# A change to a kernel

A Trainium2 kernel in raw Bass. Each change is traced through the code before it is run; then its result is given, and at the end why.

## The inputs

From the reference program:

~~~python
kernel_name = 'mk_gnn_ffn_d4_gnn_r32_0ce687'
~~~

The reference program's inputs, by name, type and shape:

~~~text
x: float32 [3125, 256]
src: int32 [53125]
dst: int32 [53125]
edge_type_8: int32 [53125]
edge_weight: float32 [53125]
node_type_4: int32 [3125]
L0_gnn_W: float32 [256, 256]
L0_gnn_b: float32 [256]
L0_ffn_gate_w: float32 [256, 16]
L0_ffn_gate_b: float32 [16]
L0_ffn_w1: float32 [16, 256, 512]
L0_ffn_b1: float32 [16, 512]
L0_ffn_w2: float32 [16, 512, 256]
L0_ffn_b2: float32 [16, 256]
L0_ffn_gamma: float32 [256]
L0_ffn_beta: float32 [256]
L1_gnn_W: float32 [256, 256]
L1_gnn_b: float32 [256]
L1_gnn_W1: float32 [256, 256]
L1_gnn_b1: float32 [256]
L1_gnn_W2: float32 [256, 256]
L1_gnn_b2: float32 [256]
L1_ffn_Wg: float32 [256, 8]
L1_ffn_bg: float32 [8]
L1_ffn_bias: float32 [8]
L1_ffn_W1: float32 [8, 256, 512]
L1_ffn_b1: float32 [8, 512]
L1_ffn_W2: float32 [8, 512, 256]
L1_ffn_b2: float32 [8, 256]
L2_gnn_Wk: float32 [4, 256, 256]
L2_gnn_bk: float32 [4, 256]
L2_gnn_Wq: float32 [4, 256, 256]
L2_gnn_bq: float32 [4, 256]
L2_gnn_Wv: float32 [4, 256, 256]
L2_gnn_bv: float32 [4, 256]
L2_gnn_Wa: float32 [4, 256, 256]
L2_gnn_ba: float32 [4, 256]
L2_gnn_rel_att: float32 [8, 8, 32, 32]
L2_gnn_rel_msg: float32 [8, 8, 32, 32]
L2_gnn_rel_pri: float32 [8, 8]
L2_gnn_skip: float32 [4]
L2_ffn_Wr: float32 [256, 8]
L2_ffn_br: float32 [8]
L2_ffn_W1: float32 [8, 256, 256]
L2_ffn_b1: float32 [8, 256]
L2_ffn_g1: float32 [8, 256]
L2_ffn_be1: float32 [8, 256]
L2_ffn_m1: float32 [8, 256]
L2_ffn_v1: float32 [8, 256]
L2_ffn_W2: float32 [8, 256, 256]
L2_ffn_b2: float32 [8, 256]
L2_ffn_g2: float32 [8, 256]
L2_ffn_be2: float32 [8, 256]
L2_ffn_m2: float32 [8, 256]
L2_ffn_v2: float32 [8, 256]
L2_ffn_Wo: float32 [8, 256, 256]
L2_ffn_bo: float32 [8, 256]
L3_gnn_W0: float32 [256, 256]
L3_gnn_as0: float32 [4, 64]
L3_gnn_ad0: float32 [4, 64]
L3_gnn_b0: float32 [256]
L3_gnn_W1: float32 [256, 256]
L3_gnn_as1: float32 [4, 64]
L3_gnn_ad1: float32 [4, 64]
L3_gnn_b1: float32 [256]
L3_gnn_W2: float32 [256, 256]
L3_gnn_as2: float32 [1, 256]
L3_gnn_ad2: float32 [1, 256]
L3_gnn_b2: float32 [256]
L3_ffn_W_gat: float32 [256, 16]
L3_ffn_att_src: float32 [4, 4]
L3_ffn_att_dst: float32 [4, 4]
L3_ffn_b_gat: float32 [16]
L3_ffn_ln_gamma: float32 [16]
L3_ffn_ln_beta: float32 [16]
L3_ffn_W1: float32 [4, 256, 512]
L3_ffn_b1: float32 [4, 512]
L3_ffn_W2: float32 [4, 512, 256]
L3_ffn_b2: float32 [4, 256]
L3_ffn_edge_index: int32 [2, 32768]
~~~

## The kernel

This version passes the check below. Parts that the changes do not touch are left out, as marked.

~~~python
from contextlib import ExitStack
import numpy as np
import concourse.bass as bass
from concourse import mybir
P = 128
N = 3125
D = 256
TILES = (N + P - 1) // P
NP = TILES * P
LAST = N - (TILES - 1) * P
KC = D // P
CHUNK = 512
# ... lines 13 to 15 left out
I32 = mybir.dt.int32
ALU = mybir.AluOpType
ACT = mybir.ActivationFunctionType
AX = mybir.AxisListType.X
LN_EPS = 1e-5
class Chain:
    def __init__(self, eng, sem, base=0):
        self.eng, self.sem, self.n = eng, sem, base
# ... lines 24 to 27 left out
    def mark(self, instruction):
        instruction.then_inc(self.sem, 1)
        self.n = self.n + 1
    def settle(self):
        self.eng.wait_ge(self.sem, self.n)
class Semaphores:
    MOST = 100
    def __init__(self):
        self.held, self.stack, self.kept = [], ExitStack(), ExitStack()
    def take(self, nc, ctx, stage, begins=True):
        if begins and len(self.held) > self.MOST:
            self.clear(nc)
        def sem(name, pool_dma=False):
            if pool_dma:
                return self.kept.enter_context(nc.semaphore(f"{stage}_{name}"))
            self.held.append(self.stack.enter_context(nc.semaphore(f"{stage}_{name}")))
            return self.held[-1]
# ... lines 45 to 49 left out
            def _(sp):
                at = 0
                for n in range(1, len(held) + 1):
                    if n == len(held) or held[n] != held[n - 1] + 1:
                        sp.sem_clear(range(held[at], held[n - 1] + 1))
                        at = n
# ... lines 56 to 60 left out
        self.nc, self.dram = nc, dram
        sb = lambda name, shape, dt=F32: ctx.enter_context(nc.sbuf_tensor(name, shape, dt))
# ... lines 63 to 67 left out
        self.ident = sb("identity", [P, P])
# ... lines 69 to 73 left out
def tools(nc, ctx, stage):
    sb = lambda name, shape, dt=F32: ctx.enter_context(nc.sbuf_tensor(f"{stage}_{name}", shape, dt))
    ps = lambda name, shape, dt=F32: ctx.enter_context(nc.psum_tensor(f"{stage}_{name}", shape, dt))
    sem = SEMAPHORES.take(nc, ctx, stage)
    return sb, ps, sem
def load_nodes(nc, st, stage, x):
    with ExitStack() as ctx:
        sb, ps, sem = tools(nc, ctx, stage)
# ... lines 82 to 84 left out
            def _(dve):
                nc.vector.memset(st.x[:, TILES - 1, :], 0.0).then_inc(cleared, 1)
                nc.vector.memset(st.ones_row[:, :], 1.0).then_inc(cleared, 1)
            @block.sync
            def _(sp):
                full = N - LAST
                sp.dma_start(st.x[:, 0:TILES - 1, :], x[0:full, :].rearrange("(t p) f -> p t f", p=P)).then_inc(loaded, 16)
                sp.wait_ge(cleared, 2)
                sp.dma_start(st.x[0:LAST, TILES - 1, :], x[full:N, :]).then_inc(loaded, 16)
                sp.wait_ge(loaded, 32)
            @block.gpsimd
            def _(pool):
                nc.gpsimd.memset(st.ident[:, :], 0.0).then_inc(ident_ready, 1)
                pool.wait_ge(ident_ready, 1)
                nc.gpsimd.affine_select(out=st.ident[:, :], in_=st.ident[:, :], compare_op=ALU.not_equal, fill=1.0,
                                        base=0, pattern=[[-1, P]], channel_multiplier=1).then_inc(ident_ready, 1)
                pool.wait_ge(ident_ready, 2)
def store_nodes(nc, st, stage, out):
    with ExitStack() as ctx:
        sb, ps, sem = tools(nc, ctx, stage)
        stored = sem("stored")
        with nc.Block() as block:
            @block.sync
            def _(sp):
                full = N - LAST
                sp.dma_start(out[0:full, :].rearrange("(t p) f -> p t f", p=P), st.x[:, 0:TILES - 1, :]).then_inc(stored, 16)
                sp.dma_start(out[full:N, :], st.x[0:LAST, TILES - 1, :]).then_inc(stored, 16)
                sp.wait_ge(stored, 32)
def norm_nodes(nc, st, stage, src, dst, transpose, scale=None):
    with ExitStack() as ctx:
        sb, ps, sem = tools(nc, ctx, stage)
# ... lines 116 to 119 left out
        turned = ps("turned", [P, 4, 4, P])
        chain, normed, transposed, copied = sem("chain"), sem("normed"), sem("transposed"), sem("copied")
# ... lines 122 to 166 left out
        sb, ps, sem = tools(nc, ctx, stage)
        turned = ps("turned", [P, 4, 4, P])
# ... lines 169 to 179 left out
            def _(act):
                for t in range(0, TILES, 2):
                    act.wait_ge(transposed, t + 1)
                    nc.scalar.copy(st.aT[:, :, t * P:(t + 1) * P], turned[:, t % 4, 0:KC, :]).then_inc(copied_by_act, 1)
            @block.vector
            def _(dve):
                for t in range(1, TILES, 2):
                    dve.wait_ge(transposed, t + 1)
                    nc.vector.tensor_copy(st.aT[:, :, t * P:(t + 1) * P], turned[:, t % 4, 0:KC, :]).then_inc(copied_by_dve, 1)
def linear_nodes(nc, st, stage, weight, bias, width, finish):
    with ExitStack() as ctx:
        sb, ps, sem = tools(nc, ctx, stage)
        w = sb("weight", [P, KC, width])
        b = sb("bias", [1, width]) if bias is not None else None
        acc = ps("acc", [P, 4, CHUNK])
        loaded, chain, multiplied, finished = sem("loaded"), sem("chain"), sem("multiplied"), sem("finished")
        extra = finish.prepare(nc, ctx, stage) if hasattr(finish, "prepare") else None
        with nc.Block() as block:
            @block.sync
            def _(sp):
                sp.dma_start(w[:, :, :], weight.rearrange("(c p) m -> p c m", p=P)).then_inc(loaded, 16)
                if b is not None:
                    sp.dma_start(b[0:1, :], bias.rearrange("(o m) -> o m", o=1)).then_inc(loaded, 16)
            @block.tensor
            def _(pe):
                pe.wait_ge(loaded, 16 if b is None else 32)
                for t in range(TILES):
                    if t >= 4:
                        pe.wait_ge(finished, t - 3)
                    for c in range(KC):
                        last = nc.tensor.matmul(acc[:, t % 4, 0:width], st.aT[:, c, t * P:(t + 1) * P], w[:, c, :],
                                                start=(c == 0), stop=(b is None and c == KC - 1))
                    if b is not None:
                        last = nc.tensor.matmul(acc[:, t % 4, 0:width], st.ones_row[0:1, 0:P], b[0:1, :],
                                                start=False, stop=True)
                    last.then_inc(multiplied, 1)
            @block.vector
            def _(dve):
                link = Chain(dve, chain)
                for t in range(TILES):
                    dve.wait_ge(multiplied, t + 1)
                    finish(nc, link, t, acc[:, t % 4, 0:width], extra).then_inc(finished, 1)
def route_top2(nc, link, v, experts, logits, gates):
    shape = [P, TILES, experts]
    wide = lambda a: a.unsqueeze(2).to_broadcast(shape)
    top1, top2, m, hot1, hot2, work, rank = v
    link(nc.vector.tensor_reduce(top1[:, :], logits[:, :, :], AX, ALU.max))
    source, top = logits, top1
    for hot in (hot1, hot2):
# ... lines 229 to 238 left out
class Experts:
    def __init__(self, experts, hidden, router, router_bias, layers, w_out, b_out, top2, func, norms=None, router_bias2=None):
        self.experts, self.hidden, self.router, self.router_bias = experts, hidden, router, router_bias
        self.layers, self.w_out, self.b_out, self.top2, self.func = layers, w_out, b_out, top2, func
        self.norms, self.router_bias2 = norms, router_bias2
def gate_nodes(nc, st, stage, ex, gates, given=None):
    E = ex.experts
    with ExitStack() as ctx:
        sb, ps, sem = tools(nc, ctx, stage)
# ... lines 248 to 252 left out
        v += [sb(n, [P, TILES, E]) for n in ("hot1", "hot2", "work", "rank")]
        ranks = sb("ranks", [P, E], I32)
        acc = ps("acc", [P, 512])
        acc3 = acc[:, 0:TILES * E].rearrange("p (t e) -> p t e", e=E)
        loaded, chain, multiplied, ranked, shifted, exped = (
            sem(n) for n in ("loaded", "chain", "multiplied", "ranked", "shifted", "exped"))
        biases = [] if given is not None else [ex.router_bias] + ([ex.router_bias2] if ex.router_bias2 is not None else [])
        with nc.Block() as block:
            @block.sync
            def _(sp):
                if given is not None:
                    return
                sp.dma_start(w[:, :, :], ex.router.rearrange("(c p) m -> p c m", p=P)).then_inc(loaded, 16)
                for k, bias in enumerate(biases):
                    sp.dma_start(b[0:1, k, :], bias.rearrange("(o m) -> o m", o=1)).then_inc(loaded, 16)
            @block.gpsimd
            def _(pool):
                nc.gpsimd.iota(ranks[:, :], pattern=[[-1, E]], base=E, channel_multiplier=0).then_inc(ranked, 1)
            @block.tensor
            def _(pe):
# ... lines 273 to 275 left out
                for t in range(TILES):
# ... lines 277 to 279 left out
                    for k in range(len(biases)):
                        last = nc.tensor.matmul(acc3[:, t, :], st.ones_row[0:1, 0:P], b[0:1, k, :],
                                                start=False, stop=(k == len(biases) - 1))
                last.then_inc(multiplied, 1)
            @block.scalar
            def _(act):
                act.wait_ge(shifted, 1)
                if ex.top2:
                    nc.scalar.activation(v[1][:, :], v[1][:, :], ACT.Exp).then_inc(exped, 1)
                else:
                    nc.scalar.activation(g[:, :, :], g[:, :, :], ACT.Exp).then_inc(exped, 1)
            @block.vector
            def _(dve):
                link = Chain(dve, chain)
                wide = lambda a: a.unsqueeze(2).to_broadcast([P, TILES, E])
                top1, top2, m, hot1, hot2, work, rank = v
                dve.wait_ge(ranked, 1)
                link(nc.vector.tensor_copy(rank[:, :, :], ranks[:, :].unsqueeze(1).to_broadcast([P, TILES, E])))
                if given is None:
                    dve.wait_ge(multiplied, 1)
                link(nc.vector.tensor_copy(logits[:, :, :], acc3 if given is None else given[:, :, :]))
# ... lines 301 to 312 stand in the diff
                    dve.wait_ge(exped, 1)
                    link(nc.vector.tensor_reduce(m[:, :], g[:, :, :], AX, ALU.add))
                    link(nc.vector.reciprocal(m[:, :], m[:, :]))
                    link(nc.vector.tensor_tensor(gates[:, :, :].rearrange("p e t -> p t e"), g[:, :, :], wide(m[:, :]), ALU.mult))
def mix_experts(nc, st, stage, ex, gates, acc):
    E, H = ex.experts, ex.hidden
    HC = H // P
    L = len(ex.layers)
    with ExitStack() as ctx:
        sb, ps, sem = tools(nc, ctx, stage)
        w_first = sb("w_first", [P, 2, KC, H])
        w_mid = sb("w_mid", [P, 2, HC, H]) if L == 2 else None
        w_last = sb("w_last", [P, 2, HC, D])
        b_hidden = sb("b_hidden", [P, 2, L, HC])
        bn = sb("bn", [P, L, 5, E, HC]) if ex.norms else None
        scale_all = sb("scale_all", [P, L, E, HC]) if ex.norms else None
# ... lines 329 to 331 left out
        b_last = sb("b_last", [E, D])
        gatesT = sb("gates_transposed", [E, NP])
        gate_now = sb("gate_now", [P, 2, TILES])
        hidden = sb("hidden", [P, 2, HC, CHUNK])
        hidden2 = sb("hidden2", [P, 2, HC, CHUNK]) if L == 2 else None
        pre = ps("pre", [P, 4, CHUNK])
        post = ps("post", [P, 4, CHUNK])
        loads = 2 + L + (1 if L == 2 else 0)
        weights_loaded = [sem(f"weights_loaded{k}") for k in range(2)]
        bias_loaded, pre_ready, pre_used, post_ready, post_used, chain, act_chain, turned, gate_copied, bn_ready = (
            sem(n) for n in ("bias_loaded", "pre_ready", "pre_used", "post_ready", "post_used", "chain",
# ... lines 343 to 345 left out
        with nc.Block() as block:
            @block.sync
            def _(sp):
                sp.dma_start(b_last[:, :], ex.b_out).then_inc(bias_loaded, 16)
# ... lines 350 to 353 left out
                with sp.Fori(0, E // 2) as i:
                    for k in range(2):
                        sp.wait_ge(post_ready, (i * 2 + k) * TILES + 1)
                        e = i * 2 + k
                        one = lambda a: a[bass.ds(e, 1)]
                        sp.dma_start(w_first[:, k, :, :], one(ex.layers[0][0]).rearrange("o (c p) h -> p (o c) h", p=P)).then_inc(weights_loaded[k], 16)
                        sp.dma_start(w_last[:, k, :, :], one(ex.w_out).rearrange("o (p j) d -> p (o j) d", p=P)).then_inc(weights_loaded[k], 16)
                        for l in range(L):
                            sp.dma_start(b_hidden[:, k, l, :], one(ex.layers[l][1]).rearrange("o (p j) -> p (o j)", p=P)).then_inc(weights_loaded[k], 16)
                        if L == 2:
                            sp.dma_start(w_mid[:, k, :, :], one(ex.layers[1][0]).rearrange("o (p j) h -> p (o j) h", p=P)).then_inc(weights_loaded[k], 16)
            @block.tensor
            def _(pe):
                for t in range(TILES):
                    if t >= 4:
                        pe.wait_ge(post_used, t - 3)
                    nc.tensor.transpose(post[0:E, t % 4, 0:P], gates[:, :, t], st.ident[:, :]).then_inc(turned, 1)
                pe.wait_ge(bias_loaded, 16)
                pe.wait_ge(post_used, TILES)
                for t in range(TILES):
                    if t >= 4:
                        pe.wait_ge(post_used, TILES + t - 3)
                    nc.tensor.matmul(post[:, t % 4, 0:D], gatesT[:, t * P:(t + 1) * P], b_last[:, :],
                                     start=True, stop=True).then_inc(post_ready, 1)
                pe.wait_ge(post_used, 2 * TILES)
                pre_per, post_per = L * HC * NC, TILES
                with pe.Fori(0, E // 2) as i:
                    for k in range(2):
# ... lines 382 to 384 left out
                        for q, (at, n) in enumerate(CHUNKS):
                            for l in range(L):
# ... lines 387 to 390 left out
                                for j in range(HC):
                                    pe.wait_ge(pre_used, e * pre_per + n_pre + 1)
                                    C = KC if l == 0 else HC
                                    for c in range(C):
                                        last = nc.tensor.matmul(pre[:, n_pre % 4, 0:n], w[:, k, c, j:H:HC], src(c),
                                                                start=(c == 0), stop=(c == C - 1))
                                    last.then_inc(pre_ready, 1)
# ... lines 398 to 400 left out
                            for t in range(at // P, (at + n) // P):
                                pe.wait_ge(post_used, e * post_per + 2 * TILES + (t - 3 if t >= 4 else 0))
                                o = t * P - at
                                for j in range(HC):
                                    last = nc.tensor.matmul(post[:, t % 4, 0:D], top[:, q % 2, j, o:o + P], w_last[:, k, j, :],
# ... lines 406 to 473 left out
        sb, ps, sem = tools(nc, ctx, stage)
        g, b = sb("gamma", [P, D]), sb("beta", [P, D])
        stats, moments, rstd = sb("stats", [P, TILES, 6]), sb("moments", [P, TILES, 2]), sb("rstd", [P, TILES])
        loaded, chain, moments_ready, rooted = sem("loaded"), sem("chain"), sem("moments_ready"), sem("rooted")
        with nc.Block() as block:
            @block.sync
            def _(sp):
                sp.dma_start(g[:, :], gamma.partition_broadcast(P)).then_inc(loaded, 16)
                sp.dma_start(b[:, :], beta.partition_broadcast(P)).then_inc(loaded, 16)
            @block.scalar
            def _(act):
                act.wait_ge(moments_ready, 1)
                nc.scalar.activation(rstd[:, :], rstd[:, :], ACT.Sqrt).then_inc(rooted, 1)
# ... lines 487 to 518 left out
        sb, ps, sem = tools(nc, ctx, stage)
# ... lines 520 to 547 left out
        loaded, chain, consts, iotas = sem("loaded"), sem("chain"), sem("consts"), sem("iotas")
# ... lines 549 to 558 left out
        tick = sem("tick")
# ... lines 560 to 711 left out
def build_masks(nc, st, stage, table, mask):
    view = table[0:NP * NP, :].rearrange("(c p d) o -> p c (d o)", p=P, d=NP)
    with ExitStack() as ctx:
        sb, ps, sem = tools(nc, ctx, stage)
# ... lines 716 to 718 left out
        turned = ps("turned", [P, 4, 512])
        loaded = [sem(f"loaded{k}") for k in range(3)]
        stored = [sem(f"stored{k}") for k in range(2)]
        transposed, compared, diagonal, const = sem("transposed"), sem("compared"), sem("diagonal"), sem("const")
        groups = [(c, min(4, TILES - c)) for c in range(0, TILES, 4)]
        G = len(groups)
# ... lines 725 to 768 left out
        sb, ps, sem = tools(nc, ctx, stage)
        positive = sb("positive", [P, TILES])
        chain, floored, rooted = sem("chain"), sem("floored"), sem("rooted")
# ... lines 772 to 784 left out
            def _(act):
                act.wait_ge(floored, 2)
                for a in (st.deg_in, st.deg_weight):
                    nc.scalar.activation(a[:, :], a[:, :], ACT.Sqrt).then_inc(rooted, 1)
# ... lines 789 to 791 left out
        sb, ps, sem = tools(nc, ctx, stage)
        block_in = sb("block_in", [P, 3, TILES, P])
        acc = ps("acc", [P, 2, 512])
        loaded = [sem(f"loaded{k}") for k in range(3)]
        multiplied, finished, chain = sem("multiplied"), sem("finished"), sem("chain")
# ... lines 797 to 841 left out
    def __init__(self, dst, own, factor, bias):
        self.dst, self.own, self.factor, self.bias = dst, own, factor, bias
# ... lines 844 to 857 left out
        sb, ps, sem = tools(nc, ctx, stage)
        squares = sb("squares", [P, TILES, D])
        length = sb("length", [P, TILES])
        chain, summed, rooted = sem("chain"), sem("summed"), sem("rooted")
# ... lines 862 to 874 left out
            def _(act):
                act.wait_ge(summed, 1)
                nc.scalar.activation(length[:, :], length[:, :], ACT.Sqrt).then_inc(rooted, 1)
# ... lines 878 to 897 left out
        flat = st.b_flat[:, 0:TILES * self.cols].rearrange("p (t c) -> p t c", c=self.cols)
        self.flat = flat
# ... lines 900 to 903 left out
def attention_values(nc, st, stage, att, weight, att_src, att_dst, scores):
    H, W = att.heads, att.width
    HW = H * W
    with ExitStack() as ctx:
        sb, ps, sem = tools(nc, ctx, stage)
# ... lines 909 to 911 left out
        acc = ps("acc", [P, 4, CHUNK])
        loaded, chain, folded, multiplied, finished = (sem(n) for n in ("loaded", "chain", "folded", "multiplied", "finished"))
        with nc.Block() as block:
            @block.sync
            def _(sp):
                sp.dma_start(w[:, :, 0:HW], weight.rearrange("(c p) m -> p c m", p=P)).then_inc(loaded, 16)
                for n, a in enumerate((att_src, att_dst)):
                    sp.dma_start(vectors[:, n, :], a.rearrange("h w -> (h w)").partition_broadcast(P)).then_inc(loaded, 16)
# ... lines 920 to 944 left out
    H = att.heads
    with ExitStack() as ctx:
        sb, ps, sem = tools(nc, ctx, stage)
        more = sb("rows", [P, 2, NP]) if H > 2 else None
# ... lines 949 to 952 left out
        turned = ps("turned", [P, 4, 512])
        loaded = [sem(f"loaded{k}") for k in range(3)]
        chain, transposed, copied, reduced = (sem(n) for n in ("chain", "transposed", "copied", "reduced"))
        with nc.Block() as block:
            @block.sync
            def _(sp):
                for t in range(TILES):
                    if t >= 3:
                        sp.wait_ge(reduced, (t - 2) * H)
                    sp.dma_start(mask_in[:, t % 3, :], mask[t * P:(t + 1) * P, :]).then_inc(loaded[t % 3], 16)
# ... lines 963 to 1002 left out
def attention_sums(nc, st, stage, att, table, scores, shifts, finish):
    H, G = att.heads, len(att.groups)
    view = table[0:NP * NP, :].rearrange("(r d) o -> r (d o)", d=NP)
    with ExitStack() as ctx:
        sb, ps, sem = tools(nc, ctx, stage)
        rows = sb("rows", [P, 2, H, CHUNK])
# ... lines 1009 to 1012 left out
        acc = ps("acc", [P, 4, 512])
        turned = ps("turned", [P, 2, 512])
        final = ps("final", [P, 2, 512])
        loaded = [sem(f"loaded{k}") for k in range(4)]
        chain, transposed, copied, exped, weighed, summed, drained, final_ready, finished = (
            sem(n) for n in ("chain", "transposed", "copied", "exped", "weighed", "summed", "drained", "final_ready", "finished"))
        used = sem("used")
# ... lines 1020 to 1123 left out
    def __init__(self, att, target, bias, add=False):
        self.att, self.target, self.bias, self.add = att, target, bias, add
# ... lines 1126 to 1136 left out
        H, W = self.att.heads, self.att.width
        bias, _, inverse, average = extra
# ... lines 1139 to 1151 left out
        sb, ps, sem = tools(nc, ctx, stage)
        chain, clipped, exped = sem("chain"), sem("clipped"), sem("exped")
# ... lines 1154 to 1166 left out
            def _(act):
                for n, t in enumerate(range(0, TILES, 5)):
                    act.wait_ge(clipped, n + 1)
                    nc.scalar.activation(st.b[:, t:t + 5, :], st.b[:, t:t + 5, :], ACT.Exp).then_inc(exped, 1)
def attend(nc, st, stage, att, table, mask, weight, att_src, att_dst, finish):
    with ExitStack() as ctx:
        sb, ps, sem = tools(nc, ctx, stage)
        scores = sb("scores", [P, TILES, 2, att.heads])
# ... lines 1175 to 1189 left out
TYPES, RELATIONS, HEADS = 4, 8, 8
# ... lines 1191 to 1196 left out
        sb, ps, sem = tools(nc, ctx, stage)
        w = sb("weight", [P, TYPES, KC, D])
        b = sb("bias", [1, TYPES, D])
        acc = ps("acc", [P, 2, TYPES, 512])
        loaded, chain, multiplied, finished = sem("loaded"), sem("chain"), sem("multiplied"), sem("finished")
        with nc.Block() as block:
            @block.sync
            def _(sp):
                for k in range(TYPES):
                    sp.dma_start(w[:, k, :, :], weight[k].rearrange("(c p) m -> p c m", p=P)).then_inc(loaded, 16)
                    sp.dma_start(b[0:1, k, :], bias[k:k + 1, :]).then_inc(loaded, 16)
# ... lines 1208 to 1237 left out
        sb, ps, sem = tools(nc, ctx, stage)
        kinds = sb("kinds", [P, TILES], I32)
        kinds_f = sb("kinds_f", [P, TILES])
        gate = sb("gate", [P, TYPES])
        cleared, loaded, chain, gated = sem("cleared"), sem("loaded"), sem("chain"), sem("gated")
# ... lines 1243 to 1252 left out
            def _(act):
                act.wait_ge(loaded, 48)
                nc.scalar.activation(gate[:, :], gate[:, :], ACT.Sigmoid).then_inc(gated, 1)
# ... lines 1256 to 1270 left out
        sb, ps, sem = tools(nc, ctx, stage)
        stored = sem("stored")
        with nc.Block() as block:
            @block.sync
            def _(sp):
                sp.dma_start(table.rearrange("(t p) f -> p t f", p=P), src[:, :, :]).then_inc(stored, 16)
                sp.wait_ge(stored, 16)
def relate_rows(nc, st, stage, relation, priority, table):
    with ExitStack() as ctx:
        sb, ps, sem = tools(nc, ctx, stage)
        blocks = sb("blocks", [P, KC, RELATIONS, P])
        pri = sb("pri", [P, RELATIONS, HEADS])
        rows = sb("rows", [P, 2, RELATIONS, D])
        acc = ps("acc", [P, 2, 4, 512])
        cleared, loaded, ready, chain, multiplied = (sem(n) for n in ("cleared", "loaded", "ready", "chain", "multiplied"))
        stored = [sem(f"stored{k}") for k in range(2)]
# ... lines 1287 to 1322 left out
            def _(act):
                for t in range(TILES):
                    if t >= 2:
                        act.wait_ge(stored[t % 2], 16 * (t // 2))
                    copy_half(act, nc.scalar.copy, copied[0], t, 0)
# ... lines 1328 to 1346 left out
        sb, ps, sem = tools(nc, ctx, stage)
        fill = sb("fill", [P, run])
        cleared, stored = sem("cleared"), sem("stored")
        with nc.Block() as block:
            @block.vector
            def _(dve):
                nc.vector.memset(fill[:, :], value).then_inc(cleared, 1)
# ... lines 1354 to 1366 left out
        sb, ps, sem = tools(nc, ctx, stage)
        raw = [sb(n, [P, cols + AHEAD], I32) for n in ("src_raw", "dst_raw", "kind_raw")]
        value = [sb(n, [P, cols + AHEAD]) for n in ("src_value", "dst_value", "kind_value")]
        cleared, loaded, chain = sem("cleared"), sem("loaded"), sem("chain")
        with nc.Block() as block:
            @block.sync
            def _(sp):
                sp.wait_ge(cleared, 3)
                for a, r in zip((src, dst, kind), raw):
                    sp.dma_start(r[0:full, 0:cols], a[0:full * cols].rearrange("(p c) -> p c", c=cols)).then_inc(loaded, 16)
                    if rest:
                        sp.dma_start(r[full:full + 1, 0:rest], a[full * cols:edges].rearrange("(o c) -> o c", o=1)).then_inc(loaded, 16)
# ... lines 1379 to 1392 left out
    RING = len(max_tables)
# ... lines 1394 to 1396 left out
        sb, ps, sem = tools(nc, ctx, stage)
# ... lines 1398 to 1401 left out
        index = sb("index", [P, RING, 3], I32)
# ... lines 1403 to 1538 left out
            def _(sp):
                for k, table in enumerate(max_tables):
                    sp.dma_start(part[:, k, :], view(table)).then_inc(loaded, 16)
                sp.wait_ge(chain, len(max_tables) - 1)
                sp.dma_start(view(max_tables[0]), part[:, 0, :]).then_inc(stored, 16)
                sp.wait_ge(stored, 16)
            @block.vector
            def _(dve):
                link = Chain(dve, chain)
                dve.wait_ge(loaded, 16 * len(max_tables))
                for k in range(1, len(max_tables)):
                    link(nc.vector.tensor_tensor(part[:, 0, :], part[:, 0, :], part[:, k, :], ALU.max))
# ... lines 1551 to 1669 left out
def average_segments(nc, st, stage, sum_tables, dst):
    view = [table[0:SEGMENTS, :].rearrange("(t p r) f -> t p r f", p=P, r=RELATIONS) for table in sum_tables]
    with ExitStack() as ctx:
# ... lines 1673 to 1679 left out
        chain, used = sem("chain"), sem("used")
        with nc.Block() as block:
            @block.sync
            def _(sp):
                for t in range(TILES):
                    if t >= 2:
                        sp.wait_ge(used, t - 1)
                    sp.dma_start(s[:, t % 2, :, :], view[0][t]).then_inc(loaded[t % 2], 16)
                    sp.dma_start(more[:, t % 2, :, :], view[1][t]).then_inc(loaded[t % 2], 16)
# ... lines 1689 to 1723 left out
def layer2_gnn(nc, st, d):
    dram = lambda name, rows, cols: nc.dram_tensor(name, (rows, cols), F32, kind="Internal").ap()
# ... lines 1726 to 1734 left out
    with ExitStack() as ctx:
        sb, ps, sem = tools(nc, ctx, "l2")
# ... lines 1737 to 1748 left out
        with ExitStack() as edges:
            own = lambda name, shape, dt=F32: edges.enter_context(nc.sbuf_tensor(f"l2_{name}", shape, dt))
            lists = own("lists", [P, cols + AHEAD, 3], I32)
            cells, scores = own("cells", [P, cols], I32), own("scores", [P, cols, HEADS])
# ... lines 1753 to 1760 left out
def score_experts(nc, st, stage, agg, gamma, beta, scores, heads, experts):
    W = heads * experts
    with ExitStack() as ctx:
        sb, ps, sem = tools(nc, ctx, stage)
# ... lines 1765 to 1768 left out
        with nc.Block() as block:
            @block.sync
            def _(sp):
                sp.dma_start(g[:, :], gamma.partition_broadcast(P)).then_inc(loaded, 16)
                sp.dma_start(b[:, :], beta.partition_broadcast(P)).then_inc(loaded, 16)
            @block.scalar
            def _(act):
                act.wait_ge(floored, 1)
                nc.scalar.activation(rstd[:, :], rstd[:, :], ACT.Sqrt).then_inc(rooted, 1)
            @block.vector
            def _(dve):
                link = Chain(dve, chain)
                by_node = lambda a: a[:, :].unsqueeze(2).to_broadcast([P, TILES, W])
                by_column = lambda a: a[:, :].unsqueeze(1).to_broadcast([P, TILES, W])
                v = agg[:, :, :]
                link(nc.vector.tensor_reduce(mean[:, :], v, AX, ALU.add))
                link(nc.vector.tensor_scalar(mean[:, :], mean[:, :], 1.0 / W, None, ALU.mult))
                link(nc.vector.tensor_tensor(v, v, by_node(mean), ALU.subtract))
                link(nc.vector.tensor_tensor(square[:, :, :], v, v, ALU.mult))
                link(nc.vector.tensor_reduce(rstd[:, :], square[:, :, :], AX, ALU.add))
                nc.vector.tensor_scalar(rstd[:, :], rstd[:, :], 1.0 / W, LN_EPS, ALU.mult, ALU.add).then_inc(floored, 1)
                dve.wait_ge(rooted, 1)
                link(nc.vector.reciprocal(rstd[:, :], rstd[:, :]))
                link(nc.vector.tensor_tensor(v, v, by_node(rstd), ALU.mult))
                dve.wait_ge(loaded, 32)
                link(nc.vector.tensor_tensor(v, v, by_column(g), ALU.mult))
# ... lines 1795 to 1816 stand in the diff
                 [(d["L2_ffn_W1"], d["L2_ffn_b1"]), (d["L2_ffn_W2"], d["L2_ffn_b2"])],
# ... lines 1818 to 1824 stand in the diff
    norm_nodes(nc, st, "f3_norm", st.x, st.a, True)
    att = Attention(st, heads, experts)
    with ExitStack() as ctx:
        sb, ps, sem = tools(nc, ctx, "f3")
        agg, scores = sb("agg", [P, TILES, heads * experts]), sb("expert_scores", [P, TILES, experts])
# ... lines 1830 to 1846 stand in the diff
        build_masks(nc, st, "mask", count_table, mask)
# ... lines 1848 to 1860 stand in the diff
    import numpy as _np
    import concourse.bacc as _bacc
    from concourse import mybir as _mybir
    from concourse.bass_utils import run_bass_kernel_spmd as _run
    nc = _bacc.Bacc("TRN2", target_bir_lowering=False, num_devices=1)
    arrays, d = {}, {}
    for name, value in inputs.items():
        a = _np.ascontiguousarray(value)
        arrays[f"in_{name}"] = a
        d[name] = nc.dram_tensor(f"in_{name}", a.shape, _mybir.dt.from_np(a.dtype), kind="ExternalInput").ap()
    out = nc.dram_tensor("out_nodes", inputs["x"].shape, _mybir.dt.float32, kind="ExternalOutput").ap()
# ... lines 1872 to 1874 stand in the diff
~~~

## The check

Each version is built for the chip and then run in the instruction-level simulator with its race detector on. The run must end, and the outputs must be finite and agree with the reference within bounds. A version can fail by a data race, a semaphore race, a deadlock, NaN or inf, wrong values, a read of memory that it has not written, or a refusal by the build. The simulator fills memory that was never written with NaN and refuses most reads of bytes that still belong to an earlier tile. The race detector takes semaphore waits and drains, with what follows from them, as order. Queue order serves between TensorE's matmuls and transposes, except in the row-tile case below; on another engine it does not order a compute instruction's write after an earlier compute instruction's read, whatever the distance. It also counts as data races, when nothing orders them, two engines on one PSUM bank and 32-partition quadrant, reads included; two matmuls from different row tiles of one tiling mode into one bank and quadrant; and two Pool instructions in which different Q7 cores both read or both write the same 16 partitions, the cores being counted from each operand's start partition. A wait on an engine's compute instruction covers its earlier compute instructions. Most reads of SBUF or PSUM bytes last written under another tensor's name are refused, padding included.

## Change 1, to the kernel above

~~~diff
--- before.py
+++ after.py
@@ -301,12 +301,12 @@
                 if ex.top2:
                     route_top2(nc, link, v, E, logits, g)
                     nc.vector.tensor_copy(m[:, :], m[:, :]).then_inc(shifted, 1)
+                    link.mark(nc.vector.tensor_copy(gates.hot[:, 0, :, :], hot1[:, :, :]))
+                    link.mark(nc.vector.tensor_copy(gates.hot[:, 1, :, :], hot2[:, :, :]))
                     dve.wait_ge(exped, 1)
                     link(nc.vector.tensor_scalar(m[:, :], top2[:, :], 1.0, None, ALU.add))
-                    link(nc.vector.reciprocal(m[:, :], m[:, :]))
-                    link(nc.vector.tensor_tensor(hot2[:, :, :], hot2[:, :, :], wide(top2[:, :]), ALU.mult))
-                    link(nc.vector.tensor_tensor(hot1[:, :, :], hot1[:, :, :], hot2[:, :, :], ALU.add))
-                    link(nc.vector.tensor_tensor(gates[:, :, :].rearrange("p e t -> p t e"), hot1[:, :, :], wide(m[:, :]), ALU.mult))
+                    link(nc.vector.reciprocal(gates.gate[:, 0, :], m[:, :]))
+                    link(nc.vector.tensor_tensor(gates.gate[:, 1, :], gates.gate[:, 0, :], top2[:, :], ALU.mult))
                 else:
                     link(nc.vector.tensor_reduce(m[:, :], logits[:, :, :], AX, ALU.max))
                     nc.vector.tensor_tensor(g[:, :, :], logits[:, :, :], wide(m[:, :]), ALU.subtract).then_inc(shifted, 1)
@@ -1795,22 +1795,22 @@
                 link(nc.vector.tensor_tensor(v, v, by_column(b), ALU.add))
                 link(nc.vector.tensor_reduce(scores[:, :, :], agg[:, :, :].rearrange("p t (h e) -> p t e h", h=heads), AX, ALU.add))
                 link(nc.vector.tensor_scalar(scores[:, :, :], scores[:, :, :], 1.0 / heads, None, ALU.mult))
-def mixture(nc, st, stage, ex, acc, given=None):
+def mixture(nc, st, stage, ex, acc):
     with ExitStack() as ctx:
         gates = ctx.enter_context(nc.sbuf_tensor(f"{stage}_gates", [P, ex.experts, TILES], F32))
-        gate_nodes(nc, st, stage + "_gate", ex, gates, given)
+        gate_nodes(nc, st, stage + "_gate", ex, gates)
         mix_experts(nc, st, stage + "_mix", ex, gates, acc)
-def layer0_ffn(nc, st, d):
+def layer0_ffn(nc, st, d, slots):
     ex = Experts(16, 512, d["L0_ffn_gate_w"], d["L0_ffn_gate_b"], [(d["L0_ffn_w1"], d["L0_ffn_b1"])],
                  d["L0_ffn_w2"], d["L0_ffn_b2"], True, ACT.Relu)
     norm_nodes(nc, st, "f0_norm", st.x, st.a, True)
-    mixture(nc, st, "f0", ex, st.a)
+    best_two(nc, st, "f0", ex, *slots, st.a)
     norm_add(nc, st, "f0_add", d["L0_ffn_gamma"], d["L0_ffn_beta"])
-def layer1_ffn(nc, st, d):
+def layer1_ffn(nc, st, d, slots):
     ex = Experts(8, 512, d["L1_ffn_Wg"], d["L1_ffn_bg"], [(d["L1_ffn_W1"], d["L1_ffn_b1"])],
                  d["L1_ffn_W2"], d["L1_ffn_b2"], True, ACT.Relu, router_bias2=d["L1_ffn_bias"])
     norm_nodes(nc, st, "f1_norm", st.x, st.a, True)
-    mixture(nc, st, "f1", ex, st.x)
+    best_two(nc, st, "f1", ex, *slots, st.x)
 def layer2_ffn(nc, st, d):
     norms = [[d[f"L2_ffn_{a}{l}"] for a in ("g", "be", "m", "v")] for l in (1, 2)]
     ex = Experts(8, 256, d["L2_ffn_Wr"], d["L2_ffn_br"],
@@ -1818,7 +1818,7 @@
                  d["L2_ffn_Wo"], d["L2_ffn_bo"], False, ACT.Relu, norms=norms)
     norm_nodes(nc, st, "f2_norm", st.x, st.a, True)
     mixture(nc, st, "f2", ex, st.x)
-def layer3_ffn(nc, st, d, table, mask):
+def layer3_ffn(nc, st, d, table, mask, slots):
     heads, experts = d["L3_ffn_att_src"].shape
     ex = Experts(experts, 512, None, None, [(d["L3_ffn_W1"], d["L3_ffn_b1"])],
                  d["L3_ffn_W2"], d["L3_ffn_b2"], True, ACT.Gelu)
@@ -1830,17 +1830,18 @@
         attend(nc, st, "f3a", att, table, mask, d["L3_ffn_W_gat"], d["L3_ffn_att_src"], d["L3_ffn_att_dst"],
                Averaged(att, agg, d["L3_ffn_b_gat"]))
         score_experts(nc, st, "f3_scores", agg, d["L3_ffn_ln_gamma"], d["L3_ffn_ln_beta"], scores, heads, experts)
-        transpose_nodes(nc, st, "f3_turn", st.a)
-        mixture(nc, st, "f3", ex, st.x, given=scores)
+        best_two(nc, st, "f3", ex, *slots, st.x, given=scores)
 def network(nc, d, out):
     SEMAPHORES.__init__()
     with ExitStack() as ctx:
         dram = lambda name, shape, dt=F32: nc.dram_tensor(name, shape, dt, kind="Internal").ap()
         count_table, weight_table, count_table2 = (dram(n, (CELLS, 1)) for n in ("edge_counts", "edge_weights", "edge_counts2"))
         mask, mask2 = dram("edge_mask", (NP, NP), BF16), dram("edge_mask2", (NP, NP), BF16)
+        slots = dram("slot_rows", ((WINDOWS + RING3) * P, D)), dram("slot_outs", (WINDOWS * P, D))
         st = State(nc, ctx, d)
         load_nodes(nc, st, "load", d["x"])
         fill_tables(nc, "clear", [count_table, weight_table, count_table2], 0.0, 10)
+        fill_tables(nc, "clear_slots", slots[:1], 0.0, RING3)
         pairs = d["L3_ffn_edge_index"]
         build_tables(nc, st, "build", d["src"], d["dst"], d["edge_weight"], pairs[0, :], pairs[1, :],
                      count_table, weight_table, count_table2)
@@ -1848,13 +1849,13 @@
         build_masks(nc, st, "mask2", count_table2, mask2)
         degree_factors(nc, st, "factors")
         layer0_gnn(nc, st, d, count_table)
-        layer0_ffn(nc, st, d)
+        layer0_ffn(nc, st, d, slots)
         layer1_gnn(nc, st, d, weight_table)
-        layer1_ffn(nc, st, d)
+        layer1_ffn(nc, st, d, slots)
         layer2_gnn(nc, st, d)
         layer2_ffn(nc, st, d)
         layer3_gnn(nc, st, d, count_table, mask)
-        layer3_ffn(nc, st, d, count_table2, mask2)
+        layer3_ffn(nc, st, d, count_table2, mask2, slots)
         store_nodes(nc, st, "store", out)
         SEMAPHORES.clear(nc)
 def kernel(**inputs):
@@ -1872,3 +1873,258 @@
     network(nc, d, out)
     r = _run(nc, [arrays], core_ids=[0])
     return r.results[0]["out_nodes"]
+RING3 = 3
+windows_of = lambda experts: -(-((2 * TILES * P + experts * (P - 1)) // P) // RING3) * RING3
+WINDOWS = windows_of(16)
+class Picks:
+    def __init__(self, nc, ctx, stage, experts):
+        sb = lambda name, shape, dt=F32: ctx.enter_context(nc.sbuf_tensor(f"{stage}_{name}", shape, dt))
+        self.windows = windows_of(experts)
+        self.hot = sb("hot", [P, 2, TILES, experts])
+        self.gate = sb("gate", [P, 2, TILES])
+        self.place = sb("place", [P, 2, TILES], I32)
+        self.owners = sb("owners", [P, self.windows + 2, 2])
+def number_slots(nc, st, stage, ex, picks):
+    E, W = ex.experts, picks.windows + 2
+    TE = TILES * E
+    with ExitStack() as ctx:
+        sb, ps, sem = tools(nc, ctx, stage)
+        both = sb("both", [P, TILES, E])
+        before = sb("before", [P, P])
+        ones = sb("ones", [P, P])
+        numbers_i, numbers = sb("numbers_i", [P, W], I32), sb("numbers", [P, W])
+        lane_i, lane = sb("lane_i", [P, 1], I32), sb("lane", [P, 1])
+        starts = sb("starts", [P, TILES + 1, E])
+        beyond = sb("beyond", [P, E, TILES])
+        used = sb("used", [P, E])
+        first = sb("first", [P, E + 1])
+        rank = sb("rank", [P, TILES, E])
+        slot = sb("slot", [P, 2, TILES])
+        passed = sb("passed", [P, W, E])
+        ranks, totals = ps("ranks", [P, 512]), ps("totals", [P, 512])
+        consts, chain, summed, counted = sem("consts"), sem("chain"), sem("summed"), sem("counted")
+        with nc.Block() as block:
+            @block.gpsimd
+            def _(pool):
+                nc.gpsimd.iota(numbers_i[:, :], pattern=[[1, W]], base=0, channel_multiplier=0).then_inc(consts, 1)
+                nc.gpsimd.iota(lane_i[:, :], pattern=[[0, 1]], base=0, channel_multiplier=1).then_inc(consts, 1)
+                nc.gpsimd.memset(ones[:, :], 1.0).then_inc(consts, 1)
+                nc.gpsimd.memset(before[:, :], 1.0).then_inc(consts, 1)
+                pool.wait_ge(consts, 4)
+                nc.gpsimd.affine_select(out=before[:, :], in_=before[:, :], compare_op=ALU.is_gt, fill=0.0, base=0,
+                                        pattern=[[1, P]], channel_multiplier=-1).then_inc(consts, 1)
+            @block.tensor
+            def _(pe):
+                pe.wait_ge(consts, 5)
+                pe.wait_ge(counted, 1)
+                flat = both[:, :, :].rearrange("p t e -> p (t e)")
+                nc.tensor.matmul(ranks[:, 0:TE], before[:, :], flat, start=True, stop=True).then_inc(summed, 1)
+                nc.tensor.matmul(totals[:, 0:TE], ones[:, :], flat, start=True, stop=True).then_inc(summed, 1)
+            @block.vector
+            def _(dve):
+                link = Chain(dve, chain)
+                nc.vector.tensor_tensor(both[:, :, :], picks.hot[:, 0, :, :], picks.hot[:, 1, :, :], ALU.add).then_inc(counted, 1)
+                link.mark(nc.vector.memset(starts[:, 0, :], 0.0))
+                link.mark(nc.vector.memset(first[:, 0:1], 0.0))
+                dve.wait_ge(consts, 5)
+                link.mark(nc.vector.tensor_copy(numbers[:, :], numbers_i[:, :]))
+                link.mark(nc.vector.tensor_copy(lane[:, :], lane_i[:, :]))
+                link.settle()
+                dve.wait_ge(summed, 2)
+                for t in range(TILES):
+                    link(nc.vector.tensor_tensor(starts[:, t + 1, :], starts[:, t, :], totals[:, t * E:(t + 1) * E], ALU.add))
+                link(nc.vector.tensor_scalar(beyond[:, 0, :], numbers[:, 0:TILES], float(P), None, ALU.mult))
+                for e in range(E - 1, -1, -1):
+                    link(nc.vector.tensor_scalar(beyond[:, e, :], beyond[:, 0, :], starts[:, TILES, e:e + 1], None, ALU.is_lt))
+                link(nc.vector.tensor_reduce(used[:, :], beyond[:, :, :], AX, ALU.add))
+                for e in range(E):
+                    link(nc.vector.tensor_tensor(first[:, e + 1:e + 2], first[:, e:e + 1], used[:, e:e + 1], ALU.add))
+                link(nc.vector.tensor_tensor(rank[:, :, :], starts[:, 0:TILES, :], ranks[:, 0:TE].rearrange("p (t e) -> p t e", e=E), ALU.add))
+                link(nc.vector.tensor_scalar(used[:, :], first[:, 0:E], float(P), None, ALU.mult))
+                link(nc.vector.tensor_tensor(rank[:, :, :], rank[:, :, :], used[:, :].unsqueeze(1).to_broadcast([P, TILES, E]), ALU.add))
+                for j in range(2):
+                    link(nc.vector.tensor_tensor(both[:, :, :], picks.hot[:, j, :, :], rank[:, :, :], ALU.mult))
+                    link(nc.vector.tensor_reduce(slot[:, j, :], both[:, :, :], AX, ALU.add))
+                link(nc.vector.tensor_copy(picks.place[:, :, :], slot[:, :, :]))
+                link(nc.vector.tensor_copy(passed[:, :, :], first[:, 1:E + 1].unsqueeze(1).to_broadcast([P, W, E])))
+                link(nc.vector.tensor_tensor(passed[:, :, :], passed[:, :, :], numbers[:, :].unsqueeze(2).to_broadcast([P, W, E]), ALU.is_le))
+                link(nc.vector.tensor_reduce(numbers[:, :], passed[:, :, :], AX, ALU.add))
+                link(nc.vector.tensor_scalar(picks.owners[:, :, 1], numbers[:, :], float(E - 1), None, ALU.min))
+                link(nc.vector.tensor_scalar(picks.owners[:, :, 0], picks.owners[:, :, 1], float(P), lane[:, 0:1], ALU.mult, ALU.add))
+def send_nodes(nc, st, stage, picks, slot_rows):
+    with ExitStack() as ctx:
+        sb, ps, sem = tools(nc, ctx, stage)
+        sent = sem("sent", pool_dma=True)
+        with nc.Block() as block:
+            @block.gpsimd
+            def _(pool):
+                for t in range(TILES):
+                    for j in range(2):
+                        pool.indirect_dma_start(out=slot_rows, out_offset=bass.IndirectOffsetOnAxis(ap=picks.place[:, j, t:t + 1], axis=0),
+                                                in_=st.a[:, t, :], in_offset=None).then_inc(sent, 16)
+                pool.wait_ge(sent, 16 * 2 * TILES)
+def expert_windows(nc, st, stage, ex, picks, slot_rows, slot_outs):
+    H = ex.hidden
+    HC = H // P
+    W = picks.windows
+    first_rows = ex.layers[0][0].rearrange("e (p c) h -> (e p) (c h)", c=KC)
+    last_rows = ex.w_out.rearrange("e (p j) d -> (e p) (j d)", j=HC)
+    bias_rows = ex.layers[0][1].rearrange("e (p j) -> (e p) j", j=HC)
+    with ExitStack() as ctx:
+        sb, ps, sem = tools(nc, ctx, stage)
+        index = sb("index", [P, RING3, 2], I32)
+        w_first = sb("w_first", [P, RING3, KC, H])
+        w_last = sb("w_last", [P, RING3, HC, D])
+        b_first = sb("b_first", [P, RING3, HC])
+        b_last = sb("b_last", [P, RING3, D])
+        rows = sb("rows", [P, RING3, D])
+        rowsT = sb("rows_transposed", [P, RING3, KC, P])
+        hidden = sb("hidden", [P, RING3, HC, P])
+        y = sb("y", [P, RING3, D])
+        turned = ps("turned", [P, 512])
+        pre = ps("pre", [P, RING3, 512])
+        post = ps("post", [P, RING3, 512])
+        listed, tick, rows_turned, turned_out, pre_ready, hidden_ready, post_ready, y_ready = (
+            sem(n) for n in ("listed", "tick", "rows_turned", "turned_out", "pre_ready", "hidden_ready", "post_ready", "y_ready"))
+        rows_loaded = [sem(f"rows_loaded{k}") for k in range(RING3)]
+        stored = [sem(f"stored{k}") for k in range(RING3)]
+        fetched = [sem(f"fetched{k}", pool_dma=True) for k in range(RING3)]
+        window = lambda table, w: table[bass.ds(w * P, P), :]
+        with nc.Block() as block:
+            @block.sync
+            def _(sp):
+                for k in range(RING3):
+                    sp.sem_inc(stored[k], 16)
+                    sp.dma_start(rows[:, k, :], slot_rows[k * P:(k + 1) * P, :]).then_inc(rows_loaded[k], 16)
+                with sp.Fori(0, W // RING3) as i:
+                    for k in range(RING3):
+                        w = i * RING3 + k
+                        sp.wait_ge(rows_turned, w + 1)
+                        sp.dma_start(rows[:, k, :], window(slot_rows, w + 3)).then_inc(rows_loaded[k], 16)
+                        sp.wait_ge(y_ready, w + 4)
+                        sp.dma_start(window(slot_outs, w), y[:, k, :]).then_inc(stored[k], 16)
+                for k in range(RING3):
+                    sp.wait_ge(rows_loaded[k], 16 * (W // RING3 + 1))
+                    sp.wait_ge(stored[k], 16 * (W // RING3 + 1))
+            @block.gpsimd
+            def _(pool):
+                def fetch(k):
+                    for out, table, n in ((w_first[:, k, :, :].rearrange("p c h -> p (c h)"), first_rows, 0),
+                                          (b_first[:, k, :], bias_rows, 0),
+                                          (w_last[:, k, :, :].rearrange("p j d -> p (j d)"), last_rows, 0),
+                                          (b_last[:, k, :], ex.b_out, 1)):
+                        pool.indirect_dma_start(out=out, out_offset=None, in_=table,
+                                                in_offset=bass.IndirectOffsetOnAxis(ap=index[:, k, n:n + 1], axis=0)).then_inc(fetched[k], 16)
+                for k in range(2):
+                    pool.wait_ge(listed, k + 1)
+                    fetch(k)
+                with pool.Fori(0, W // RING3) as i:
+                    for k in range(RING3):
+                        w = i * RING3 + k
+                        pool.wait_ge(listed, w + 3)
+                        pool.wait_ge(y_ready, w + 3)
+                        pool.sem_inc(tick, 1)
+                        fetch((k + 2) % RING3)
+                for k in range(RING3):
+                    pool.wait_ge(fetched[k], 64 * (W // RING3 + (k < 2)))
+            @block.tensor
+            def _(pe):
+                def turn(w, k, round):
+                    pe.wait_ge(rows_loaded[k], round * 16 + 16)
+                    pe.wait_ge(turned_out, w + 1)
+                    for c in range(KC):
+                        last = nc.tensor.transpose(turned[:, c * P:(c + 1) * P], rows[:, k, c:D:KC], st.ident[:, :])
+                    last.then_inc(rows_turned, 1)
+                def first_layer(w, k, round):
+                    pe.wait_ge(turned_out, w + 2)
+                    pe.wait_ge(fetched[k], round * 64 + 64)
+                    for j in range(HC):
+                        for c in range(KC):
+                            last = nc.tensor.matmul(pre[:, k, j * P:(j + 1) * P], w_first[:, k, c, j:H:HC], rowsT[:, k, c, :],
+                                                    start=(c == 0), stop=(c == KC - 1))
+                    last.then_inc(pre_ready, 1)
+                pe.sem_inc(pre_ready, 1)
+                pe.sem_inc(post_ready, 3)
+                turn(0, 0, 0)
+                turn(1, 1, 0)
+                first_layer(0, 0, 0)
+                with pe.Fori(0, W // RING3) as i:
+                    for k in range(RING3):
+                        w = i * RING3 + k
+                        first_layer(w + 1, (k + 1) % RING3, i + (k + 1) // RING3)
+                        turn(w + 2, (k + 2) % RING3, i + (k + 2) // RING3)
+                        pe.wait_ge(hidden_ready, w + 1)
+                        pe.wait_ge(y_ready, w + 1)
+                        for j in range(HC):
+                            last = nc.tensor.matmul(post[:, k, 0:D], hidden[:, k, j, :], w_last[:, k, j, :],
+                                                    start=(j == 0), stop=(j == HC - 1))
+                        last.then_inc(post_ready, 1)
+            @block.scalar
+            def _(act):
+                def put_index(w, k):
+                    nc.scalar.copy(index[:, k, :], picks.owners[:, bass.ds(w, 1), :].rearrange("p o n -> p (o n)")).then_inc(listed, 1)
+                def activate(w, k):
+                    act.wait_ge(pre_ready, w + 2)
+                    act.wait_ge(post_ready, w + 1)
+                    for j in range(HC):
+                        last = nc.scalar.activation(hidden[:, k, j, :], pre[:, k, j * P:(j + 1) * P], ex.func, bias=b_first[:, k, j:j + 1])
+                    last.then_inc(hidden_ready, 1)
+                for k in range(2):
+                    put_index(k, k)
+                activate(0, 0)
+                with act.Fori(0, W // RING3) as i:
+                    for k in range(RING3):
+                        w = i * RING3 + k
+                        put_index(w + 2, (k + 2) % RING3)
+                        activate(w + 1, (k + 1) % RING3)
+            @block.vector
+            def _(dve):
+                def take_turned(w, k):
+                    dve.wait_ge(rows_turned, w + 1)
+                    nc.vector.tensor_copy(rowsT[:, k, :, :].rearrange("p c n -> p (c n)"), turned[:, 0:D]).then_inc(turned_out, 1)
+                dve.sem_inc(turned_out, 1)
+                dve.sem_inc(y_ready, 3)
+                take_turned(0, 0)
+                take_turned(1, 1)
+                with dve.Fori(0, W // RING3) as i:
+                    for k in range(RING3):
+                        w = i * RING3 + k
+                        dve.wait_ge(pre_ready, w + 1)
+                        take_turned(w + 2, (k + 2) % RING3)
+                        dve.wait_ge(post_ready, w + 4)
+                        dve.wait_ge(stored[k], i * 16 + 16)
+                        nc.vector.tensor_tensor(y[:, k, :], post[:, k, 0:D], b_last[:, k, :], ALU.add).then_inc(y_ready, 1)
+def collect_nodes(nc, st, stage, picks, slot_outs, acc):
+    RING = 4
+    with ExitStack() as ctx:
+        sb, ps, sem = tools(nc, ctx, stage)
+        got = sb("got", [P, RING, 2, D])
+        gathered = [sem(f"gathered{k}", pool_dma=True) for k in range(RING)]
+        chain, used = sem("chain"), sem("used")
+        with nc.Block() as block:
+            @block.gpsimd
+            def _(pool):
+                for t in range(TILES):
+                    if t >= RING:
+                        pool.wait_ge(used, t - RING + 1)
+                    for j in range(2):
+                        pool.indirect_dma_start(out=got[:, t % RING, j, :], out_offset=None, in_=slot_outs,
+                                                in_offset=bass.IndirectOffsetOnAxis(ap=picks.place[:, j, t:t + 1], axis=0)).then_inc(gathered[t % RING], 16)
+            @block.vector
+            def _(dve):
+                link = Chain(dve, chain)
+                for t in range(TILES):
+                    dve.wait_ge(gathered[t % RING], 32 * (t // RING + 1))
+                    link(nc.vector.scalar_tensor_tensor(out=acc[:, t, :], in0=got[:, t % RING, 0, :], scalar=picks.gate[:, 0, t:t + 1],
+                                                        in1=acc[:, t, :], op0=ALU.mult, op1=ALU.add))
+                    nc.vector.scalar_tensor_tensor(out=acc[:, t, :], in0=got[:, t % RING, 1, :], scalar=picks.gate[:, 1, t:t + 1],
+                                                   in1=acc[:, t, :], op0=ALU.mult, op1=ALU.add).then_inc(used, 1)
+def best_two(nc, st, stage, ex, slot_rows, slot_outs, acc, given=None):
+    with ExitStack() as ctx:
+        picks = Picks(nc, ctx, stage, ex.experts)
+        slot_outs = slot_outs[0:picks.windows * P, :]
+        gate_nodes(nc, st, stage + "_gate", ex, picks, given)
+        number_slots(nc, st, stage + "_number", ex, picks)
+        send_nodes(nc, st, stage + "_send", picks, slot_rows)
+        expert_windows(nc, st, stage + "_experts", ex, picks, slot_rows, slot_outs)
+        collect_nodes(nc, st, stage + "_collect", picks, slot_outs, acc)
~~~

### Trace

1. Hunks in order.
- `gate_nodes`, top-2 branch: two marked copies into `gates.hot`, and weights into `gates.gate`. The dense `gates` write goes.
- `mixture` loses `given`; layers 0, 1 and 3 call `best_two`; `f3_turn` goes.
- `network`: DRAM pair `slots`, and a new `fill_tables` call on its first table.
- New: `Picks`, `number_slots` (2 PSUM banks), `send_nodes` (50 scatters), `expert_windows` (ring of 3, 7 PSUM banks), `collect_nodes` (ring of 4).

2. Sizes. TILES = 25, NP = 3200. For 16 experts, (6400+2032)//128 = 65, rounded to 66 windows; for 8, 7416//128 = 57, already a multiple of 3. Every node including padding picks two experts, so the sum of ceilings is at most 65 or 57. `slot_rows` has 69*128 rows. The reader reaches window W-1+3 = 68, which ends exactly at the table.

3. Gate branch. Can `m` be overwritten early? Its in-place copy raises `shifted`, ACT waits for that, and `exped` comes back before `tensor_scalar(m...)`. The marked copies read `hot1` and `hot2`, which nothing later writes. Gates are 1/(1+e) and e/(1+e), as before. Layer 2 has `top2` False and keeps the dense tensor. The inside of `route_top2` is left out; the old code also read `hot2` after it.

4. `number_slots` order. Pool makes four increments of `consts`, waits for 4, then does the select, giving 5. PE waits for 5 and `counted` 1. DVE settles its memsets and copies, then waits `summed` 2, which frees `both` for rewriting and makes both banks safe to read. TE = 400 columns fits a bank, and only one input of each DVE op is in PSUM.

5. Numbering values. `before[p,i]` is 1 where i-p > 0, so the matmul counts earlier partitions: an exclusive rank. `starts` accumulates tile totals. `beyond` descends from e=15 to 0, so row 0, the source, is replaced last. Its count of n*128 < total is the ceiling. `first` is the prefix in windows. `used` is overwritten only after the linked prefix loop. Slots are distinct integers below 2^24. Owners: the count of `first[e+1] <= w`, capped at E-1; column 0 is owner*128+lane. These agree with `(e p)` table rows.

6. Scatter. 50 DMAs write `slot_rows` with no wait between them. Do they collide? Within one tile and j, ranks differ by partition or expert; across tiles `starts` separates them; for one node the two experts differ. No row repeats, so the Trainium skill's warning about duplicate indices does not apply. Whether the detector takes actual rows or the whole table cannot be read from printed lines. The source `st.a` is written in earlier blocks; in layer 3 the removed `f3_turn` read it at this very point, so it still held the normed nodes.

7. Unfilled slots. Their bytes come from the zero fill or an earlier layer's rows: finite and written under the same name, provided `fill_tables` covers the table. 17664 elements per partition divide by 3 into 5888; its body is left out. `slot_outs` is stored for every window before any gather.

8. Layouts. `w_first` partition p, c is d = 2p+c; `rows[:, k, c:D:KC]` transposed gives the same. `j:H:HC` gives h = 4p+j, matching `(p j)` for biases and `w_last`. HC = 4, so `pre` uses exactly 512 columns. Each j group finishes before the next start clears the bank's bits, so no partial sum is lost.

9. Ring, PE side. `turn(w)` waits `turned_out` w+1: seed 1 plus w copies, so the one bank is empty. `first_layer(w)` waits w+2, so its own copy is done. At iteration w, `first_layer(w+1)` writes the `pre` bank of w-2, whose `hidden_ready` PE waited for at iteration w-2. `post` slot k is freed by `y_ready` w+1: seed 3, so additions 0..w-3 are done. At w=0 the seed alone passes.

10. Ring, ACT. `activate(w+1)` waits `pre_ready` w+3, seed 1 plus w+2 layers, and `post_ready` w+2, seed 3 plus w-1, so hidden slot w-2 is consumed. Is `put_index(w+2)` unsafe, since it has no wait and overwrites the index of w-1? `activate(w)` has already waited for `first_layer(w)`; PE had before then waited for all four gathers of w-1 through `fetched` at its full 64. Those DMAs cannot still be reading the index.

11. Ring, Pool. `fetch(w+2)` waits `y_ready` w+3: additions 0..w-1 done. The addition of w-1 follows both matmul layers and the activation of w-1, so weights and biases are free. Counts: windows 0..W+1, hence 23, 23, 22 for k = 0, 1, 2 at W = 66; the final waits ask 64*(22+1), the same, 64*22. The last `first_layer(66)` asks k=0 for 22*64+64 = 1472, met. `tick` is never waited for.

12. Ring, DVE. `take_turned(w+2)` writes the `rowsT` slot of w-1 after `pre_ready` w+1, so layer w-1 is done. The addition waits `post_ready` w+4 and `stored[k]` i*16+16: seed 16 plus i stores. All seeds other than `stored` come from the engine that makes the later increments; `stored` is seeded by SP before its own DMAs. The DMA page asks that a DMA semaphore be 0 at first use. Here it is 16; HWDGE increments only add, and the waits count the seed.

13. SP and deadlock. SP loads w+3 after `rows_turned` w+1, then waits for addition w. PE at w needs rows w+2, loaded in SP iteration w-1 after addition w-2, which depends on PE iteration w-2 and on the store of window w-5, both earlier. At w=0, rows 0..2 are preloaded. At w=65 the loaded window is 68, and the last turn is window 66+1 = 67, already present. Final `rows_loaded` counts are 1+22 per slot. No cycle appears.

14. Collect. Gather t waits `used` t-3, so tile t-4 is consumed; DVE waits 32*(t//4+1). The first multiply-add is linked before the second reads `acc`. In layer 0 `acc` is `st.a`, which the send has finished reading.

15. Space and legality. PSUM is 1+3+3 = 7 banks. The expert stage takes about 43 KiB plus 4 KiB of picks; the old mix took about 47 KiB plus 1.6 KiB, so growth is none. Gathers and scatters are issued from Pool. Pool never names PSUM. The `kept` semaphores grow by 8 per layer, 24 in all; with `held` cleared past 100 this fits unless the unseen ones are many.

16. Weighing. No fault follows from the printed lines. The riskiest accesses are the unwaited `put_index`, closed by `pe.wait_ge(fetched[k], round * 64 + 64)` through `pre_ready`, and the 50 concurrent scatters, closed by unique slots if the detector goes by rows. The forecast is a pass, with a data race on `slot_rows` as the chief remaining risk.

Verdict before the run: it passes the check (chance of passing: 76 in 100).

### Result

The version passed the check.

## Why change 1 passed

A near version failed with a semaphore race:

~~~text
SemaphoreRace: PE (I-5744) increments semaphore 196:f0_experts_pre_ready from 1 to 2 and is not ordered after DVE (I-5929)'s wait for it >= 1, which can be met by Activation (I-5846) (incremented it to 1) and also by this update: on hardware the wait may pass after either.
~~~

From that version to this one:

~~~diff
--- before.py
+++ after.py
@@ -2044,4 +2044,6 @@
                                                     start=(c == 0), stop=(c == KC - 1))
                     last.then_inc(pre_ready, 1)
+                pe.sem_inc(pre_ready, 1)
+                pe.sem_inc(post_ready, 3)
                 turn(0, 0, 0)
                 turn(1, 1, 0)
@@ -2070,6 +2072,4 @@
                 for k in range(2):
                     put_index(k, k)
-                act.sem_inc(pre_ready, 1)
-                act.sem_inc(post_ready, 3)
                 activate(0, 0)
                 with act.Fori(0, W // RING3) as i:
@@ -2123,4 +2123,5 @@
     with ExitStack() as ctx:
         picks = Picks(nc, ctx, stage, ex.experts)
+        slot_outs = slot_outs[0:picks.windows * P, :]
         gate_nodes(nc, st, stage + "_gate", ex, picks, given)
         number_slots(nc, st, stage + "_number", ex, picks)
~~~

The place that could most easily break is the pair of seeds on `pre_ready` and `post_ready`. Both semaphores start with an artificial count so that the first waits pass, and every later increment comes from PE: `last.then_inc(pre_ready, 1)` and `last.then_inc(post_ready, 1)`. In this version PE also issues the seeds, `pe.sem_inc(pre_ready, 1)` and `pe.sem_inc(post_ready, 3)`, before its first `turn`. Each semaphore then has one incrementing engine, so on `pre_ready` the value 1 comes from the seed and 2 from `first_layer(0, 0, 0)`.

In the near version ACT issued them, through `act.sem_inc(pre_ready, 1)`. The message shows the result: DVE's wait for `pre_ready` >= 1, the `dve.wait_ge(pre_ready, w + 1)` at w = 0, could be met by the Activation seed or by PE's increment from 1 to 2. Nothing ordered PE's increment after that wait or after the seed. The rule behind the message: an increment that a wait did not count, and by which the wait can also be met, must be ordered after the wait or after the increments that the wait counted.

`post_ready` had the same split, but PE's first increment of it follows `pe.wait_ge(hidden_ready, w + 1)`, which ACT meets only after its seed. No message names it, so a race there is not shown. The near diff also adds `slot_outs = slot_outs[0:picks.windows * P, :]`; the message does not concern it.

On a chip. No chip run of this version is shown, and a pass in the simulator leaves that open.

The trace in hindsight. Step 12 decided it: "All seeds other than `stored` come from the engine that makes the later increments" is the difference between the two versions that the message concerns. It names the fact without working out the race that a seed from ACT would cause, and step 16 ranks other accesses as riskiest.

Step 13's "the last turn is window 66+1 = 67" is W+1, the same window as `turn(w + 2, ...)` at w = 65. Step 15's count of `kept` semaphores holds: sent 1, fetched 3 and gathered 4 make 8, over three layers 24.

Steps 3 and 7 rested on left-out bodies. The pass settles the doubt on the 50 scatters in step 6 for the checker only.

To carry over. When a pipeline seeds a semaphore so that its first waits pass, check that the seed is issued by the engine that makes the later increments, or that those increments are ordered after the seed or after the waits that count it. Otherwise an early wait can be met by either source.
